# A change to a kernel

A Trainium2 kernel in Tile for eight cores. Each change is traced through the code before it is run; then its result is given, and at the end why.

## The inputs

From the reference program:

~~~python
kernel_name = 'mk_flamingo_gated_d1_seqx_r8_667950'
~~~

The reference program's inputs, by name, type and shape, before any split over the cores:

~~~text
x: bfloat16 [4, 256, 256]
ctx_512: bfloat16 [4, 256, 64]
g_xattn: bfloat16 [1]
g_ffn: bfloat16 [1]
L0_xattn_W_k: bfloat16 [64, 64]
L0_xattn_b_k: bfloat16 [64]
L0_xattn_ln_gamma: bfloat16 [256]
L0_xattn_ln_beta: bfloat16 [256]
L0_ffn_gate_w: bfloat16 [256, 8]
L0_ffn_gate_b: bfloat16 [8]
L0_ffn_w1: bfloat16 [8, 256, 1024]
L0_ffn_b1: bfloat16 [8, 1024]
L0_ffn_w2: bfloat16 [8, 1024, 256]
L0_ffn_b2: bfloat16 [8, 256]
~~~

## The kernel

This version passes the check below.

~~~python
from concourse import bass, mybir
F32 = mybir.dt.float32
BF16 = mybir.dt.bfloat16
ACT = mybir.ActivationFunctionType
ALU = mybir.AluOpType
AX = mybir.AxisListType
NB, S, D, F, E = 4, 256, 256, 1024, 8
LE = 4
P = 128
def input_shard_spec():
    return {
        "x": (("core_a", "core_b"), None, None),
        "ctx_512": (("core_a", "core_b"), None, None),
        "L0_ffn_w1": ("hbm", None, None),
        "L0_ffn_b1": ("hbm", None),
        "L0_ffn_w2": ("hbm", None, None),
        "L0_ffn_b2": ("hbm", None),
    }
def kernel(tc, ins, outs):
    nc = tc.nc
    ins = {k: h[tuple(slice(None) for _ in h.shape)] for k, h in ins.items()}
    x_d, ctx_d = ins["x"], ins["ctx_512"]
    out = outs[0][:, :, :]
    v, a, g, pe = nc.vector, nc.scalar, nc.gpsimd, nc.tensor
    with (
        tc.sbuf_pool(name="const", bufs=1) as cp,
        tc.sbuf_pool(name="work", bufs=2) as wp,
        tc.psum_pool(name="ps", bufs=4) as psa,
        tc.psum_pool(name="po", bufs=4) as pso,
    ):
        x_sb = cp.tile([P, 2, D], BF16, name="x_sb")
        ctx_sb = cp.tile([P, 2, 64], BF16, name="ctx_sb")
        wk_sb = cp.tile([64, 64], BF16, name="wk_sb")
        gam = cp.tile([64, 256], BF16, name="gam")
        bet = cp.tile([P, 256], BF16, name="bet")
        gg = cp.tile([P, 2], BF16, name="gg")
        b1r = cp.tile([32, P], BF16, name="b1r")
        b2r = cp.tile([LE, D], BF16, name="b2r")
        gw = cp.tile([P, 2, E], BF16, name="gw")
        gb = cp.tile([1, E], BF16, name="gb")
        w1 = [cp.tile([P, 2, F], BF16, name=f"w1_{e}") for e in range(LE)]
        w2 = [cp.tile([P, 8, D], BF16, name=f"w2_{e}") for e in range(LE)]
        a.dma_start(out=ctx_sb[:], in_=ctx_d[0].rearrange("(t p) d -> p t d", p=P))
        nc.sync.dma_start(out=x_sb[:, 0, :], in_=x_d[0, 0:P, :])
        nc.sync.dma_start(out=x_sb[:, 1, :], in_=x_d[0, P:S, :])
        a.dma_start(out=wk_sb[:], in_=ins["L0_xattn_W_k"])
        nc.sync.dma_start(out=gam[:], in_=ins["L0_xattn_ln_gamma"].unsqueeze(0).broadcast_to([64, 256]))
        a.dma_start(out=bet[:], in_=ins["L0_xattn_ln_beta"].unsqueeze(0).broadcast_to([P, 256]))
        pid = g.partition_id()
        hb = pid % 2
        gwd = ins["L0_ffn_gate_w"].rearrange("(k p) e -> p k e", p=P)
        gbd = ins["L0_ffn_gate_b"].unsqueeze(0)
        g.dma_start(out=gw[:, :, 0:LE], in_=gwd[:, :, bass.ds(hb * LE, LE)])
        g.dma_start(out=gw[:, :, LE:E], in_=gwd[:, :, bass.ds(LE - hb * LE, LE)])
        g.dma_start(out=gb[:, 0:LE], in_=gbd[:, bass.ds(hb * LE, LE)])
        g.dma_start(out=gb[:, LE:E], in_=gbd[:, bass.ds(LE - hb * LE, LE)])
        g.dma_start(out=gg[:, 0:1], in_=ins["g_xattn"].unsqueeze(0).broadcast_to([P, 1]))
        g.dma_start(out=gg[:, 1:2], in_=ins["g_ffn"].unsqueeze(0).broadcast_to([P, 1]))
        g.dma_start(out=b1r[:], in_=ins["L0_ffn_b1"].rearrange("e (c p) -> (e c) p", p=P))
        g.dma_start(out=b2r[:], in_=ins["L0_ffn_b2"])
        for e in range(LE):
            nc.sync.dma_start(out=w1[e][:], in_=ins["L0_ffn_w1"][e].rearrange("(k p) f -> p k f", p=P))
            nc.sync.dma_start(out=w2[e][:], in_=ins["L0_ffn_w2"][e].rearrange("(c p) d -> p c d", p=P))
        ident = cp.tile([P, P], BF16, name="ident")
        g.memset(ident[:], 0.0)
        g.affine_select(out=ident[:], in_=ident[:], compare_op=ALU.not_equal, fill=1.0,
                        base=0, pattern=[[-1, P]], channel_multiplier=1)
        cen = cp.tile([P, 2, 256], BF16, name="cen")
        g.memset(cen[:], -1.0 / 256)
        for jt in range(2):
            g.affine_select(out=cen[:, jt, :], in_=cen[:, jt, :], compare_op=ALU.not_equal,
                            fill=255.0 / 256, base=jt * P, pattern=[[-1, 256]], channel_multiplier=1)
        ones = cp.tile([1, P], BF16, name="ones")
        v.memset(ones[:], 1.0)
        tg = cp.tile([P, 2], F32, name="tg")
        tg0 = cp.tile([P, 2], F32, name="tg0")
        eps = cp.tile([P, 1], F32, name="eps")
        v.memset(eps[:], 1e-5)
        a.preload_act_table_set("natural_log_exp_and_others")
        a.activation(tg0[:], gg[:], ACT.Exp, scale=2.0)
        v.tensor_scalar(tg0[:], tg0[:], 1.0, None, ALU.add)
        v.reciprocal(tg0[:], tg0[:])
        v.tensor_scalar(tg[:], tg0[:], -2.0, 1.0, ALU.mult, ALU.add)
        ctxc_ps = psa.tile([P, 2, 64], F32, name="ctxc_ps", tag="a")
        for jt in range(2):
            for k in range(2):
                pe.matmul(ctxc_ps[:, jt, :], cen[:, k, jt * P:(jt + 1) * P], ctx_sb[:, k, :], start=k == 0, stop=k == 1)
        ctxc = cp.tile([P, 2, 64], BF16, name="ctxc")
        a.copy(ctxc[:], ctxc_ps[:])
        cT_ps = psa.tile([64, 256], F32, name="cT_ps", tag="a")
        for k in range(2):
            pe.matmul(cT_ps[:], ctx_sb[:, k, :], cen[:, k, :], start=k == 0, stop=k == 1)
        cT = cp.tile([64, 256], BF16, name="cT")
        v.tensor_copy(cT[:], cT_ps[:])
        g_ps = psa.tile([64, 64], F32, name="g_ps", tag="a")
        pe.matmul(g_ps[:], wk_sb[:], wk_sb[:], start=True, stop=True)
        gram = cp.tile([64, 64], BF16, name="gram")
        a.copy(gram[:], g_ps[:])
        t_ps = psa.tile([64, 256], F32, name="t_ps", tag="a")
        pe.matmul(t_ps[:], gram[:], cT[:], start=True, stop=True)
        t2 = cp.tile([64, 2, 256], BF16, name="t2")
        a.copy(t2[:, 0, :], t_ps[:])
        v.tensor_tensor(t2[:, 1, :], t_ps[:], gam[:], ALU.mult)
        b1_ps = psa.tile([P, 32], BF16, name="b1_ps", tag="a")
        pe.transpose(b1_ps[:], b1r[:], ident[:32, :32])
        b1 = cp.tile([P, 32], F32, name="b1")
        a.copy(b1[:], b1_ps[:])
        hT = cp.tile([P, 2, S], BF16, name="hT")
        acc = [cp.tile([P, D], F32, name=f"acc{t}") for t in range(2)]
        comb = [cp.tile([P, E], F32, name=f"comb{t}") for t in range(2)]
        for t in range(2):
            xt = x_sb[:, t, :]
            xT_ps = psa.tile([P, 2, P], BF16, name="xT_ps", tag="a")
            for jt in range(2):
                pe.transpose(xT_ps[:, jt, :], x_sb[:, t, jt * P:(jt + 1) * P], ident[:])
            xT = wp.tile([P, 2, P], BF16, name="xT")
            v.tensor_copy(xT[:], xT_ps[:])
            st = wp.tile([P, 6], F32, name="st")
            mv = wp.tile([P, 2], F32, name="mv")
            v.bn_stats(st[:], xt)
            v.bn_aggr(mv[:], st[:])
            epx = wp.tile([P, 1], F32, name="epx")
            v.tensor_scalar(epx[:], mv[:, 1:2], 1e-5, 256e-6, ALU.add, ALU.mult)
            o_ps = psa.tile([64, P], F32, name="o_ps", tag="a")
            for jt in range(2):
                pe.matmul(o_ps[:], ctxc[:, jt, :], xT[:, jt, :], start=jt == 0, stop=jt == 1)
            oT = wp.tile([64, P], BF16, name="oT")
            a.copy(oT[:], o_ps[:])
            z_ps = pso.tile([P, 2, 256], F32, name="z_ps", tag="o")
            pe.matmul(z_ps[:], oT[:], t2[:], start=True, stop=True)
            sz = wp.tile([P, 6], F32, name="sz")
            mz = wp.tile([P, 2], F32, name="mz")
            v.bn_stats(sz[:], z_ps[:, 0, :])
            v.bn_aggr(mz[:], sz[:])
            rs = wp.tile([P, 1], F32, name="rs")
            a.activation(rs[:], mz[:, 1:2], ACT.Ln, bias=epx[:])
            a.activation(rs[:], rs[:], ACT.Exp, scale=-0.5)
            u = wp.tile([P, 256], F32, name="u")
            v.scalar_tensor_tensor(u[:], z_ps[:, 1, :], rs[:], bet[:], ALU.mult, ALU.add)
            nm = wp.tile([P, 1], F32, name="nm")
            v.tensor_reduce(nm[:], u[:], AX.X, ALU.max, negate=True)
            ex = wp.tile([P, 256], F32, name="ex")
            sm = wp.tile([P, 1], F32, name="sm")
            a.activation(ex[:], u[:], ACT.Exp, bias=nm[:], accum_out=sm[:])
            v.reciprocal(sm[:], sm[:])
            v.tensor_scalar(sm[:], sm[:], tg[:, 0:1], None, ALU.mult)
            x1 = wp.tile([P, 256], F32, name="x1")
            v.scalar_tensor_tensor(x1[:], ex[:], sm[:], xt, ALU.mult, ALU.add)
            s1 = wp.tile([P, 6], F32, name="s1")
            m1 = wp.tile([P, 2], F32, name="m1")
            v.bn_stats(s1[:], x1[:])
            v.bn_aggr(m1[:], s1[:])
            r1 = wp.tile([P, 1], F32, name="r1")
            a.activation(r1[:], m1[:, 1:2], ACT.Ln, bias=eps[:])
            a.activation(r1[:], r1[:], ACT.Exp, scale=-0.5)
            h = wp.tile([P, 256], BF16, name="h")
            v.tensor_scalar(h[:], x1[:], m1[:, 0:1], r1[:], ALU.subtract, ALU.mult)
            hT_ps = psa.tile([P, 2, P], BF16, name="hT_ps", tag="a")
            for k in range(2):
                pe.transpose(hT_ps[:, k, :], h[:, k * P:(k + 1) * P], ident[:])
            v.tensor_copy(hT[:, :, t * P:(t + 1) * P], hT_ps[:])
            l_ps = psa.tile([P, E], F32, name="l_ps", tag="a")
            for k in range(2):
                pe.matmul(l_ps[:], hT[:, k, t * P:(t + 1) * P], gw[:, k, :], start=k == 0, stop=False)
            pe.matmul(l_ps[:], ones[:], gb[:], start=False, stop=True)
            lg = wp.tile([P, E], F32, name="lg")
            v.tensor_copy(lg[:], l_ps[:])
            mx = wp.tile([P, 8], F32, name="mx")
            v.max(mx[:], lg[:])
            nh = wp.tile([P, 1], F32, name="nh")
            v.tensor_scalar(nh[:], mx[:, 0:1], mx[:, 1:2], -0.5, ALU.add, ALU.mult)
            th = wp.tile([P, E], F32, name="th")
            a.activation(th[:], lg[:], ACT.Tanh, bias=nh[:])
            hf = wp.tile([P, 1], F32, name="hf")
            v.tensor_scalar(hf[:], tg[:, 1:2], 0.5, None, ALU.mult)
            v.tensor_scalar(th[:], th[:], 1.0, hf[:], ALU.add, ALU.mult)
            v.scalar_tensor_tensor(comb[t][:], lg[:], mx[:, 1:2], th[:], ALU.is_ge, ALU.mult)
            cb = wp.tile([P, LE], BF16, name="cb")
            v.tensor_copy(cb[:], comb[t][:, 0:LE])
            cb_ps = psa.tile([LE, P], BF16, name="cb_ps", tag="a")
            pe.transpose(cb_ps[:], cb[:], ident[:])
            cbT = wp.tile([LE, P], BF16, name="cbT")
            a.copy(cbT[:], cb_ps[:])
            bb_ps = pso.tile([P, D], F32, name="bb_ps", tag="o")
            pe.matmul(bb_ps[:], cbT[:], b2r[:], start=True, stop=True)
            v.scalar_tensor_tensor(acc[t][:], x1[:], 0.5, bb_ps[:], ALU.mult, ALU.add)
        y = [cp.tile([P, D], BF16, name=f"y{t}") for t in range(2)]
        hid = [cp.tile([P, 8, S], BF16, name=f"hid{e}") for e in range(LE)]
        def up(e):
            for c2 in range(4):
                ph = psa.tile([P, 2, S], F32, name="ph", tag="a")
                for c in range(2):
                    ft = c2 * 2 + c
                    for k in range(2):
                        pe.matmul(ph[:, c, :], w1[e][:, k, ft * P:(ft + 1) * P], hT[:, k, :], start=k == 0, stop=k == 1)
                    a.activation(hid[e][:, ft, :], ph[:, c, :], ACT.Gelu_apprx_tanh, bias=b1[:, e * 8 + ft:e * 8 + ft + 1])
        def down(e):
            for t in range(2):
                po = pso.tile([P, D], F32, name="po", tag="o")
                for ft in range(8):
                    pe.matmul(po[:], hid[e][:, ft, t * P:(t + 1) * P], w2[e][:, ft, :], start=ft == 0, stop=ft == 7)
                dst = acc[t] if e < LE - 1 else y[t]
                v.scalar_tensor_tensor(dst[:], po[:], comb[t][:, e:e + 1], acc[t][:], ALU.mult, ALU.add)
        up(0)
        for e in range(1, LE):
            up(e)
            down(e - 1)
        down(LE - 1)
        every = [cp.tile([P, 8, D], BF16, name=f"every{t}") for t in range(2)]
        fin = [cp.tile([P, 4, D], BF16, name=f"fin{t}") for t in range(2)]
        with tc.collective(replica_groups=[list(range(8))], shared_outs=[every[0][:], every[1][:]], sems=2) as cc:
            for t in range(2):
                cc.remote_dma_broadcast_einops(every[t][:], y[t][:], remote_sem=cc.sems[t], repeat="R p f -> S p R f")
            for t in range(2):
                cc.wait_inc(cc.sems[t], 16, acquire=[every[t][:]])
        for t in range(2):
            ev = every[t][:].rearrange("p (b h) d -> p b h d", h=2)
            v.tensor_tensor(fin[t][:], ev[:, :, 0, :], ev[:, :, 1, :], ALU.add)
            nc.sync.dma_start(out=out[:, t * P:(t + 1) * P, :].rearrange("b p d -> p b d"), in_=fin[t][:])
~~~

## The check

Each version is built for the chip and then run in the instruction-level simulator with its race detector on. The run must end, and the outputs must be finite and agree with the reference within bounds. A version can fail by a data race, a semaphore race, a deadlock, NaN or inf, wrong values, a read of memory that it has not written, or a refusal by the build. The simulator fills memory that was never written with NaN and refuses most reads of bytes that still belong to an earlier tile. Tile gives a tile its slot at its first write; tiles of one tag take their slots in the order in which the code first writes them, while other ready work may be reordered; a deadlock over slots is found when the kernel is built. The race detector takes semaphore waits and drains, with what follows from them, as order. Queue order serves between TensorE's matmuls and transposes, except in the row-tile case below; on another engine it does not order a compute instruction's write after an earlier compute instruction's read, whatever the distance. It also counts as data races, when nothing orders them, two engines on one PSUM bank and 32-partition quadrant, reads included; two matmuls from different row tiles of one tiling mode into one bank and quadrant; and two Pool instructions in which different Q7 cores both read or both write the same 16 partitions, the cores being counted from each operand's start partition. A wait on an engine's compute instruction covers its earlier compute instructions. Most reads of SBUF or PSUM bytes last written under another tensor's name are refused, padding included.

## Change 1, to the kernel above

~~~diff
--- before.py
+++ after.py
@@ -1,9 +1,12 @@
+import ml_dtypes
+import numpy as np
 from concourse import bass, mybir
 F32 = mybir.dt.float32
 BF16 = mybir.dt.bfloat16
 ACT = mybir.ActivationFunctionType
 ALU = mybir.AluOpType
 AX = mybir.AxisListType
+ENG = mybir.EngineType
 NB, S, D, F, E = 4, 256, 256, 1024, 8
 LE = 4
 P = 128
@@ -21,17 +24,21 @@
     ins = {k: h[tuple(slice(None) for _ in h.shape)] for k, h in ins.items()}
     x_d, ctx_d = ins["x"], ins["ctx_512"]
     out = outs[0][:, :, :]
-    v, a, g, pe = nc.vector, nc.scalar, nc.gpsimd, nc.tensor
+    v, a, g, pe, sp = nc.vector, nc.scalar, nc.gpsimd, nc.tensor, nc.sync
+    ident_d = nc.inline_tensor(np.eye(P, dtype=ml_dtypes.bfloat16), name="ident_const")
     with (
         tc.sbuf_pool(name="const", bufs=1) as cp,
         tc.sbuf_pool(name="work", bufs=2) as wp,
         tc.psum_pool(name="ps", bufs=4) as psa,
-        tc.psum_pool(name="po", bufs=4) as pso,
+        tc.psum_pool(name="po", bufs=3) as pso,
+        tc.psum_pool(name="pw", bufs=1) as psw,
+        tc.manual_schedule(engines={ENG.PE, ENG.Activation, ENG.DVE, ENG.SP, ENG.Pool}),
     ):
         x_sb = cp.tile([P, 2, D], BF16, name="x_sb")
         ctx_sb = cp.tile([P, 2, 64], BF16, name="ctx_sb")
         wk_sb = cp.tile([64, 64], BF16, name="wk_sb")
-        gam = cp.tile([64, 256], BF16, name="gam")
+        ident = cp.tile([P, P], BF16, name="ident")
+        gam = cp.tile([P, 256], BF16, name="gam")
         bet = cp.tile([P, 256], BF16, name="bet")
         gg = cp.tile([P, 2], BF16, name="gg")
         b1r = cp.tile([32, P], BF16, name="b1r")
@@ -40,12 +47,16 @@
         gb = cp.tile([1, E], BF16, name="gb")
         w1 = [cp.tile([P, 2, F], BF16, name=f"w1_{e}") for e in range(LE)]
         w2 = [cp.tile([P, 8, D], BF16, name=f"w2_{e}") for e in range(LE)]
-        a.dma_start(out=ctx_sb[:], in_=ctx_d[0].rearrange("(t p) d -> p t d", p=P))
-        nc.sync.dma_start(out=x_sb[:, 0, :], in_=x_d[0, 0:P, :])
-        nc.sync.dma_start(out=x_sb[:, 1, :], in_=x_d[0, P:S, :])
-        a.dma_start(out=wk_sb[:], in_=ins["L0_xattn_W_k"])
-        nc.sync.dma_start(out=gam[:], in_=ins["L0_xattn_ln_gamma"].unsqueeze(0).broadcast_to([64, 256]))
-        a.dma_start(out=bet[:], in_=ins["L0_xattn_ln_beta"].unsqueeze(0).broadcast_to([P, 256]))
+        sp.dma_start(out=ctx_sb[:], in_=ctx_d[0].rearrange("(t p) d -> p t d", p=P))
+        sp.dma_start(out=wk_sb[:], in_=ins["L0_xattn_W_k"])
+        sp.dma_start(out=ident[:], in_=ident_d[:, :])
+        sp.dma_start(out=x_sb[:, 0, :], in_=x_d[0, 0:P, :])
+        sp.dma_start(out=x_sb[:, 1, :], in_=x_d[0, P:S, :])
+        sp.dma_start(out=gam[:], in_=ins["L0_xattn_ln_gamma"].unsqueeze(0).broadcast_to([P, 256]))
+        sp.dma_start(out=bet[:], in_=ins["L0_xattn_ln_beta"].unsqueeze(0).broadcast_to([P, 256]))
+        g.dma_start(out=gg[:, 0:1], in_=ins["g_xattn"].unsqueeze(0).broadcast_to([P, 1]))
+        g.dma_start(out=gg[:, 1:2], in_=ins["g_ffn"].unsqueeze(0).broadcast_to([P, 1]))
+        g.dma_start(out=b1r[:], in_=ins["L0_ffn_b1"].rearrange("e (c p) -> (e c) p", p=P))
         pid = g.partition_id()
         hb = pid % 2
         gwd = ins["L0_ffn_gate_w"].rearrange("(k p) e -> p k e", p=P)
@@ -54,158 +65,200 @@
         g.dma_start(out=gw[:, :, LE:E], in_=gwd[:, :, bass.ds(LE - hb * LE, LE)])
         g.dma_start(out=gb[:, 0:LE], in_=gbd[:, bass.ds(hb * LE, LE)])
         g.dma_start(out=gb[:, LE:E], in_=gbd[:, bass.ds(LE - hb * LE, LE)])
-        g.dma_start(out=gg[:, 0:1], in_=ins["g_xattn"].unsqueeze(0).broadcast_to([P, 1]))
-        g.dma_start(out=gg[:, 1:2], in_=ins["g_ffn"].unsqueeze(0).broadcast_to([P, 1]))
-        g.dma_start(out=b1r[:], in_=ins["L0_ffn_b1"].rearrange("e (c p) -> (e c) p", p=P))
         g.dma_start(out=b2r[:], in_=ins["L0_ffn_b2"])
         for e in range(LE):
-            nc.sync.dma_start(out=w1[e][:], in_=ins["L0_ffn_w1"][e].rearrange("(k p) f -> p k f", p=P))
-            nc.sync.dma_start(out=w2[e][:], in_=ins["L0_ffn_w2"][e].rearrange("(c p) d -> p c d", p=P))
-        ident = cp.tile([P, P], BF16, name="ident")
-        g.memset(ident[:], 0.0)
-        g.affine_select(out=ident[:], in_=ident[:], compare_op=ALU.not_equal, fill=1.0,
-                        base=0, pattern=[[-1, P]], channel_multiplier=1)
-        cen = cp.tile([P, 2, 256], BF16, name="cen")
-        g.memset(cen[:], -1.0 / 256)
-        for jt in range(2):
-            g.affine_select(out=cen[:, jt, :], in_=cen[:, jt, :], compare_op=ALU.not_equal,
-                            fill=255.0 / 256, base=jt * P, pattern=[[-1, 256]], channel_multiplier=1)
+            sp.dma_start(out=w1[e][:], in_=ins["L0_ffn_w1"][e].rearrange("(k p) f -> p k f", p=P))
+            sp.dma_start(out=w2[e][:], in_=ins["L0_ffn_w2"][e].rearrange("(c p) d -> p c d", p=P))
+        a.preload_act_table_set("natural_log_exp_and_others")
+        negj = cp.tile([P, 256], BF16, name="negj")
+        v.memset(negj[:], -1.0 / 256)
         ones = cp.tile([1, P], BF16, name="ones")
         v.memset(ones[:], 1.0)
+        eps = cp.tile([P, 1], F32, name="eps")
+        v.memset(eps[:], 1e-5)
+        warm_ps = psw.tile([P, 256], F32, name="warm_ps")
+        def warm(n):
+            for _ in range(n):
+                pe.matmul(warm_ps[:], negj[:, 0:P], negj[:], start=True, stop=True)
+        warm(8)
+        ctxm_ps = psa.tile([P, 64], F32, name="ctxm_ps", tag="a")
+        for k in range(2):
+            pe.matmul(ctxm_ps[:], negj[:, 0:P], ctx_sb[:, k, :], start=k == 0, stop=k == 1)
+        cT_ps = psa.tile([64, 256], F32, name="cT_ps", tag="a")
+        for k in range(2):
+            pe.matmul(cT_ps[:], ctx_sb[:, k, :], negj[:], start=k == 0, stop=False)
+        g_ps = pso.tile([64, 64], F32, name="g_ps", tag="o")
+        pe.matmul(g_ps[:], wk_sb[:], wk_sb[:], start=True, stop=True)
+        for k in range(2):
+            pe.matmul(cT_ps[:, k * P:(k + 1) * P], ctx_sb[:, k, :], ident[:], start=False, stop=k == 1)
+        ctxc = cp.tile([P, 2, 64], BF16, name="ctxc")
+        v.tensor_tensor(ctxc[:], ctx_sb[:], ctxm_ps[:].unsqueeze(1).broadcast_to([P, 2, 64]), ALU.add)
+        gram = cp.tile([64, 64], BF16, name="gram")
+        a.copy(gram[:], g_ps[:])
+        cT = cp.tile([64, 256], BF16, name="cT")
+        v.tensor_copy(cT[:], cT_ps[:])
+        xT_ps, xT, o_ps, oT, z_ps = [], [], [], [], []
+        for t in range(2):
+            xT_ps.append(psa.tile([P, 2, P], BF16, name=f"xT_ps{t}", tag="a"))
+            xT.append(cp.tile([P, 2, P], BF16, name=f"xT{t}"))
+            oT.append(cp.tile([64, P], BF16, name=f"oT{t}"))
+        mv = cp.tile([P, 2, 2], F32, name="mv")
+        st = cp.tile([P, 2, 6], F32, name="st")
+        epx = cp.tile([P, 2], F32, name="epx")
+        def x_transposes(t):
+            for jt in range(2):
+                pe.transpose(xT_ps[t][:, jt, :], x_sb[:, t, jt * P:(jt + 1) * P], ident[:])
+        def x_stats(t):
+            v.bn_stats(st[:, t, :], x_sb[:, t, :])
+            v.bn_aggr(mv[:, t, :], st[:, t, :])
+            v.tensor_scalar(epx[:, t:t + 1], mv[:, t, 1:2], 1e-5, 256e-6, ALU.add, ALU.mult)
+        def o_mm(t):
+            o_ps.append(psa.tile([64, P], F32, name=f"o_ps{t}", tag="a"))
+            for jt in range(2):
+                pe.matmul(o_ps[t][:], ctxc[:, jt, :], xT[t][:, jt, :], start=jt == 0, stop=jt == 1)
+        t_ps = pso.tile([64, 256], F32, name="t_ps", tag="o")
+        t2 = cp.tile([64, 2, 256], BF16, name="t2")
+        x_transposes(0)
+        pe.matmul(t_ps[:], gram[:], cT[:], start=True, stop=True)
+        a.copy(xT[0][:], xT_ps[0][:])
+        x_transposes(1)
+        v.bn_stats(st[:, 0, :], x_sb[:, 0, :])
+        v.tensor_tensor(t2[:, 1, :], t_ps[:], gam[0:64, :], ALU.mult)
+        a.copy(t2[:, 0, :], t_ps[:])
+        o_mm(0)
+        v.tensor_copy(oT[0][:], o_ps[0][:])
+        a.copy(xT[1][:], xT_ps[1][:])
+        o_mm(1)
+        for t in range(2):
+            z_ps.append(pso.tile([P, 2, 256], F32, name=f"z_ps{t}", tag="o"))
+        pe.matmul(z_ps[0][:], oT[0][:], t2[:], start=True, stop=True)
+        v.bn_aggr(mv[:, 0, :], st[:, 0, :])
+        v.tensor_copy(oT[1][:], o_ps[1][:])
+        v.tensor_scalar(epx[:, 0:1], mv[:, 0, 1:2], 1e-5, 256e-6, ALU.add, ALU.mult)
+        pe.matmul(z_ps[1][:], oT[1][:], t2[:], start=True, stop=True)
+        x_stats(1)
+        b1_ps = psa.tile([P, 32], BF16, name="b1_ps", tag="a")
+        pe.transpose(b1_ps[:], b1r[:], ident[:32, :32])
+        b1 = cp.tile([P, 32], F32, name="b1")
+        warm(30)
+        def col(name):
+            return [cp.tile([P, 1], F32, name=f"{name}{t}") for t in range(2)]
+        def wide(name, dt=F32):
+            return [cp.tile([P, 256], dt, name=f"{name}{t}") for t in range(2)]
+        sz, rs, nmx, sm, s1, r1 = (col(n) for n in ("sz", "rs", "nmx", "sm", "s1", "r1"))
+        u, ex, x1, h = wide("u"), wide("ex"), wide("x1"), wide("h", BF16)
+        junk = cp.tile([P, 256], F32, name="junk")
         tg = cp.tile([P, 2], F32, name="tg")
         tg0 = cp.tile([P, 2], F32, name="tg0")
-        eps = cp.tile([P, 1], F32, name="eps")
-        v.memset(eps[:], 1e-5)
-        a.preload_act_table_set("natural_log_exp_and_others")
+        tgn = cp.tile([P, 1], F32, name="tgn")
+        nm1 = cp.tile([P, 2], F32, name="nm1")
+        for t in range(2):
+            a.activation(junk[:], z_ps[t][:, 0, :], ACT.Square, accum_out=sz[t][:])
+            a.activation(rs[t][:], sz[t][:], ACT.Ln, scale=1.0 / 256, bias=epx[:, t:t + 1])
+            a.activation(rs[t][:], rs[t][:], ACT.Exp, scale=-0.5)
         a.activation(tg0[:], gg[:], ACT.Exp, scale=2.0)
+        a.copy(b1[:], b1_ps[:])
+        for t in range(2):
+            v.scalar_tensor_tensor(u[t][:], z_ps[t][:, 1, :], rs[t][:], bet[:], ALU.mult, ALU.add)
+            v.tensor_reduce(nmx[t][:], u[t][:], AX.X, ALU.max, negate=True)
+            a.activation(ex[t][:], u[t][:], ACT.Exp, bias=nmx[t][:], accum_out=sm[t][:])
         v.tensor_scalar(tg0[:], tg0[:], 1.0, None, ALU.add)
         v.reciprocal(tg0[:], tg0[:])
         v.tensor_scalar(tg[:], tg0[:], -2.0, 1.0, ALU.mult, ALU.add)
-        ctxc_ps = psa.tile([P, 2, 64], F32, name="ctxc_ps", tag="a")
-        for jt in range(2):
+        v.tensor_scalar(tgn[:], tg[:, 0:1], 1.0 / 256, None, ALU.mult)
+        v.tensor_scalar(nm1[:], mv[:, :, 0], tgn[:], -1.0, ALU.add, ALU.mult)
+        for t in range(2):
+            v.reciprocal(sm[t][:], sm[t][:])
+            v.tensor_scalar(sm[t][:], sm[t][:], tg[:, 0:1], None, ALU.mult)
+            v.scalar_tensor_tensor(x1[t][:], ex[t][:], sm[t][:], x_sb[:, t, :], ALU.mult, ALU.add)
+            a.activation(junk[:], x1[t][:], ACT.Square, bias=nm1[:, t:t + 1], accum_out=s1[t][:])
+            a.activation(r1[t][:], s1[t][:], ACT.Ln, scale=1.0 / 256, bias=eps[:])
+            a.activation(r1[t][:], r1[t][:], ACT.Exp, scale=-0.5)
+        a.preload_act_table_set("gelu_apprx_tanh_and_others")
+        hT = cp.tile([P, 2, S], BF16, name="hT")
+        def h_tile(t):
+            v.tensor_scalar(h[t][:], x1[t][:], nm1[:, t:t + 1], r1[t][:], ALU.add, ALU.mult)
+            hT_ps = pso.tile([P, 2, P], BF16, name=f"hT_ps{t}", tag="o")
             for k in range(2):
-                pe.matmul(ctxc_ps[:, jt, :], cen[:, k, jt * P:(jt + 1) * P], ctx_sb[:, k, :], start=k == 0, stop=k == 1)
-        ctxc = cp.tile([P, 2, 64], BF16, name="ctxc")
-        a.copy(ctxc[:], ctxc_ps[:])
-        cT_ps = psa.tile([64, 256], F32, name="cT_ps", tag="a")
-        for k in range(2):
-            pe.matmul(cT_ps[:], ctx_sb[:, k, :], cen[:, k, :], start=k == 0, stop=k == 1)
-        cT = cp.tile([64, 256], BF16, name="cT")
-        v.tensor_copy(cT[:], cT_ps[:])
-        g_ps = psa.tile([64, 64], F32, name="g_ps", tag="a")
-        pe.matmul(g_ps[:], wk_sb[:], wk_sb[:], start=True, stop=True)
-        gram = cp.tile([64, 64], BF16, name="gram")
-        a.copy(gram[:], g_ps[:])
-        t_ps = psa.tile([64, 256], F32, name="t_ps", tag="a")
-        pe.matmul(t_ps[:], gram[:], cT[:], start=True, stop=True)
-        t2 = cp.tile([64, 2, 256], BF16, name="t2")
-        a.copy(t2[:, 0, :], t_ps[:])
-        v.tensor_tensor(t2[:, 1, :], t_ps[:], gam[:], ALU.mult)
-        b1_ps = psa.tile([P, 32], BF16, name="b1_ps", tag="a")
-        pe.transpose(b1_ps[:], b1r[:], ident[:32, :32])
-        b1 = cp.tile([P, 32], F32, name="b1")
-        a.copy(b1[:], b1_ps[:])
-        hT = cp.tile([P, 2, S], BF16, name="hT")
-        acc = [cp.tile([P, D], F32, name=f"acc{t}") for t in range(2)]
-        comb = [cp.tile([P, E], F32, name=f"comb{t}") for t in range(2)]
-        for t in range(2):
-            xt = x_sb[:, t, :]
-            xT_ps = psa.tile([P, 2, P], BF16, name="xT_ps", tag="a")
-            for jt in range(2):
-                pe.transpose(xT_ps[:, jt, :], x_sb[:, t, jt * P:(jt + 1) * P], ident[:])
-            xT = wp.tile([P, 2, P], BF16, name="xT")
-            v.tensor_copy(xT[:], xT_ps[:])
-            st = wp.tile([P, 6], F32, name="st")
-            mv = wp.tile([P, 2], F32, name="mv")
-            v.bn_stats(st[:], xt)
-            v.bn_aggr(mv[:], st[:])
-            epx = wp.tile([P, 1], F32, name="epx")
-            v.tensor_scalar(epx[:], mv[:, 1:2], 1e-5, 256e-6, ALU.add, ALU.mult)
-            o_ps = psa.tile([64, P], F32, name="o_ps", tag="a")
-            for jt in range(2):
-                pe.matmul(o_ps[:], ctxc[:, jt, :], xT[:, jt, :], start=jt == 0, stop=jt == 1)
-            oT = wp.tile([64, P], BF16, name="oT")
-            a.copy(oT[:], o_ps[:])
-            z_ps = pso.tile([P, 2, 256], F32, name="z_ps", tag="o")
-            pe.matmul(z_ps[:], oT[:], t2[:], start=True, stop=True)
-            sz = wp.tile([P, 6], F32, name="sz")
-            mz = wp.tile([P, 2], F32, name="mz")
-            v.bn_stats(sz[:], z_ps[:, 0, :])
-            v.bn_aggr(mz[:], sz[:])
-            rs = wp.tile([P, 1], F32, name="rs")
-            a.activation(rs[:], mz[:, 1:2], ACT.Ln, bias=epx[:])
-            a.activation(rs[:], rs[:], ACT.Exp, scale=-0.5)
-            u = wp.tile([P, 256], F32, name="u")
-            v.scalar_tensor_tensor(u[:], z_ps[:, 1, :], rs[:], bet[:], ALU.mult, ALU.add)
-            nm = wp.tile([P, 1], F32, name="nm")
-            v.tensor_reduce(nm[:], u[:], AX.X, ALU.max, negate=True)
-            ex = wp.tile([P, 256], F32, name="ex")
-            sm = wp.tile([P, 1], F32, name="sm")
-            a.activation(ex[:], u[:], ACT.Exp, bias=nm[:], accum_out=sm[:])
-            v.reciprocal(sm[:], sm[:])
-            v.tensor_scalar(sm[:], sm[:], tg[:, 0:1], None, ALU.mult)
-            x1 = wp.tile([P, 256], F32, name="x1")
-            v.scalar_tensor_tensor(x1[:], ex[:], sm[:], xt, ALU.mult, ALU.add)
-            s1 = wp.tile([P, 6], F32, name="s1")
-            m1 = wp.tile([P, 2], F32, name="m1")
-            v.bn_stats(s1[:], x1[:])
-            v.bn_aggr(m1[:], s1[:])
-            r1 = wp.tile([P, 1], F32, name="r1")
-            a.activation(r1[:], m1[:, 1:2], ACT.Ln, bias=eps[:])
-            a.activation(r1[:], r1[:], ACT.Exp, scale=-0.5)
-            h = wp.tile([P, 256], BF16, name="h")
-            v.tensor_scalar(h[:], x1[:], m1[:, 0:1], r1[:], ALU.subtract, ALU.mult)
-            hT_ps = psa.tile([P, 2, P], BF16, name="hT_ps", tag="a")
+                pe.transpose(hT_ps[:, k, :], h[t][:, k * P:(k + 1) * P], ident[:])
+            v.tensor_copy(hT[:, :, t * P:(t + 1) * P], hT_ps[:])
+        acc = wide("acc")
+        y = wide("y", BF16)
+        hid = [cp.tile([P, 8, S], BF16, name=f"hid{e}") for e in range(LE)]
+        def up_mm(ph, e, ft, t0, n):
             for k in range(2):
-                pe.transpose(hT_ps[:, k, :], h[:, k * P:(k + 1) * P], ident[:])
-            v.tensor_copy(hT[:, :, t * P:(t + 1) * P], hT_ps[:])
-            l_ps = psa.tile([P, E], F32, name="l_ps", tag="a")
-            for k in range(2):
-                pe.matmul(l_ps[:], hT[:, k, t * P:(t + 1) * P], gw[:, k, :], start=k == 0, stop=False)
-            pe.matmul(l_ps[:], ones[:], gb[:], start=False, stop=True)
-            lg = wp.tile([P, E], F32, name="lg")
-            v.tensor_copy(lg[:], l_ps[:])
-            mx = wp.tile([P, 8], F32, name="mx")
-            v.max(mx[:], lg[:])
-            nh = wp.tile([P, 1], F32, name="nh")
-            v.tensor_scalar(nh[:], mx[:, 0:1], mx[:, 1:2], -0.5, ALU.add, ALU.mult)
-            th = wp.tile([P, E], F32, name="th")
-            a.activation(th[:], lg[:], ACT.Tanh, bias=nh[:])
-            hf = wp.tile([P, 1], F32, name="hf")
-            v.tensor_scalar(hf[:], tg[:, 1:2], 0.5, None, ALU.mult)
-            v.tensor_scalar(th[:], th[:], 1.0, hf[:], ALU.add, ALU.mult)
-            v.scalar_tensor_tensor(comb[t][:], lg[:], mx[:, 1:2], th[:], ALU.is_ge, ALU.mult)
-            cb = wp.tile([P, LE], BF16, name="cb")
-            v.tensor_copy(cb[:], comb[t][:, 0:LE])
-            cb_ps = psa.tile([LE, P], BF16, name="cb_ps", tag="a")
-            pe.transpose(cb_ps[:], cb[:], ident[:])
-            cbT = wp.tile([LE, P], BF16, name="cbT")
-            a.copy(cbT[:], cb_ps[:])
-            bb_ps = pso.tile([P, D], F32, name="bb_ps", tag="o")
-            pe.matmul(bb_ps[:], cbT[:], b2r[:], start=True, stop=True)
-            v.scalar_tensor_tensor(acc[t][:], x1[:], 0.5, bb_ps[:], ALU.mult, ALU.add)
-        y = [cp.tile([P, D], BF16, name=f"y{t}") for t in range(2)]
-        hid = [cp.tile([P, 8, S], BF16, name=f"hid{e}") for e in range(LE)]
-        def up(e):
+                pe.matmul(ph, w1[e][:, k, ft * P:(ft + 1) * P], hT[:, k, t0:t0 + n], start=k == 0, stop=k == 1)
+        def gelu(e, ft, ph):
+            a.activation(hid[e][:, ft, :], ph, ACT.Gelu_apprx_tanh, bias=b1[:, e * 8 + ft:e * 8 + ft + 1])
+        def up(e, between=None):
             for c2 in range(4):
                 ph = psa.tile([P, 2, S], F32, name="ph", tag="a")
                 for c in range(2):
                     ft = c2 * 2 + c
+                    up_mm(ph[:, c, :], e, ft, 0, S)
+                    gelu(e, ft, ph[:, c, :])
+                if between is not None and c2 == 1:
+                    between()
+        def down(e, t):
+            po = pso.tile([P, D], F32, name="po", tag="o")
+            for ft in range(8):
+                pe.matmul(po[:], hid[e][:, ft, t * P:(t + 1) * P], w2[e][:, ft, :], start=ft == 0, stop=ft == 7)
+            dst = acc[t] if e < LE - 1 else y[t]
+            v.scalar_tensor_tensor(dst[:], po[:], comb[:, t, e:e + 1], acc[t][:], ALU.mult, ALU.add)
+        h_tile(0)
+        ph0 = [psa.tile([P, 2, S], F32, name="ph", tag="a") for _ in range(4)]
+        for ft in range(8):
+            up_mm(ph0[ft // 2][:, ft % 2, 0:P], 0, ft, 0, P)
+        h_tile(1)
+        l_ps = pso.tile([P, 2, E], F32, name="l_ps", tag="o")
+        for ft in range(8):
+            up_mm(ph0[ft // 2][:, ft % 2, P:S], 0, ft, P, P)
+            if ft == 1:
+                for t in range(2):
                     for k in range(2):
-                        pe.matmul(ph[:, c, :], w1[e][:, k, ft * P:(ft + 1) * P], hT[:, k, :], start=k == 0, stop=k == 1)
-                    a.activation(hid[e][:, ft, :], ph[:, c, :], ACT.Gelu_apprx_tanh, bias=b1[:, e * 8 + ft:e * 8 + ft + 1])
-        def down(e):
+                        pe.matmul(l_ps[:, t, :], hT[:, k, t * P:(t + 1) * P], gw[:, k, :], start=k == 0, stop=False)
+                    pe.matmul(l_ps[:, t, :], ones[:], gb[:], start=False, stop=True)
+        mx = cp.tile([P, 2, 8], F32, name="mx")
+        hs = cp.tile([P, 2], F32, name="hs")
+        th = cp.tile([P, 2, E], F32, name="th")
+        ge = cp.tile([P, 2, E], F32, name="ge")
+        comb = cp.tile([P, 2, E], F32, name="comb")
+        hf = cp.tile([P, 1], F32, name="hf")
+        cb = cp.tile([P, 2, LE], BF16, name="cb")
+        cbT = cp.tile([LE, 2, P], BF16, name="cbT")
+        v.tensor_scalar(hf[:], tg[:, 1:2], 0.5, None, ALU.mult)
+        for t in range(2):
+            v.max(mx[:, t, :], l_ps[:, t, :])
+        v.tensor_tensor(hs[:], mx[:, :, 0], mx[:, :, 1], ALU.add)
+        v.scalar_tensor_tensor(th[:], hs[:].unsqueeze(2).broadcast_to([P, 2, E]), -0.5, l_ps[:], ALU.mult, ALU.add)
+        v.tensor_tensor(ge[:], l_ps[:], mx[:, :, 1:2].broadcast_to([P, 2, E]), ALU.is_ge)
+        for ft in range(4):
+            gelu(0, ft, ph0[ft // 2][:, ft % 2, :])
+        a.activation(th[:], th[:], ACT.Tanh)
+        for ft in range(4, 8):
+            gelu(0, ft, ph0[ft // 2][:, ft % 2, :])
+        v.tensor_scalar(th[:], th[:], 1.0, hf[:], ALU.add, ALU.mult)
+        v.tensor_tensor(comb[:], th[:], ge[:], ALU.mult)
+        v.tensor_copy(cb[:], comb[:, :, 0:LE])
+        def gate_t():
+            cb_ps = pso.tile([LE, 2, P], BF16, name="cb_ps", tag="o")
             for t in range(2):
-                po = pso.tile([P, D], F32, name="po", tag="o")
-                for ft in range(8):
-                    pe.matmul(po[:], hid[e][:, ft, t * P:(t + 1) * P], w2[e][:, ft, :], start=ft == 0, stop=ft == 7)
-                dst = acc[t] if e < LE - 1 else y[t]
-                v.scalar_tensor_tensor(dst[:], po[:], comb[t][:, e:e + 1], acc[t][:], ALU.mult, ALU.add)
-        up(0)
-        for e in range(1, LE):
-            up(e)
-            down(e - 1)
-        down(LE - 1)
+                pe.transpose(cb_ps[:, t, :], cb[:, t, :], ident[:])
+            v.tensor_copy(cbT[:], cb_ps[:])
+        up(1, gate_t)
+        for t in range(2):
+            bb_ps = pso.tile([P, D], F32, name="bb_ps", tag="o")
+            pe.matmul(bb_ps[:], cbT[:, t, :], b2r[:], start=True, stop=True)
+            v.scalar_tensor_tensor(acc[t][:], x1[t][:], 0.5, bb_ps[:], ALU.mult, ALU.add)
+        down(0, 0)
+        down(0, 1)
+        up(2)
+        down(1, 0)
+        up(3)
+        down(1, 1)
+        for t in range(2):
+            down(2, t)
+            down(3, t)
         every = [cp.tile([P, 8, D], BF16, name=f"every{t}") for t in range(2)]
         fin = [cp.tile([P, 4, D], BF16, name=f"fin{t}") for t in range(2)]
         with tc.collective(replica_groups=[list(range(8))], shared_outs=[every[0][:], every[1][:]], sems=2) as cc:
@@ -216,4 +269,4 @@
         for t in range(2):
             ev = every[t][:].rearrange("p (b h) d -> p b h d", h=2)
             v.tensor_tensor(fin[t][:], ev[:, :, 0, :], ev[:, :, 1, :], ALU.add)
-            nc.sync.dma_start(out=out[:, t * P:(t + 1) * P, :].rearrange("b p d -> p b d"), in_=fin[t][:])
+            sp.dma_start(out=out[:, t * P:(t + 1) * P, :].rearrange("b p d -> p b d"), in_=fin[t][:])
~~~

### Trace

1. The hunks, in order.
- Imports, `ENG`, `sp`, and `ident_d`, a DRAM constant identity.
- Pools: `ps` 4, `po` 4 → 3, new `pw` 1. `manual_schedule` covers five engines.
- `ident` arrives by DMA; `gam` grows to 128 partitions. Input DMAs move to `sp`; three `g` DMAs move earlier.
- `cen` goes; `negj` (-1/256), `warm_ps`, `ctxm_ps`, and `cT_ps` with added identity matmuls come in.
- The per-`t` loop is unrolled by phase; `col` and `wide` tiles replace the `work` tiles. Variances come from Square with `accum_out`, and the mean `nm1` from a formula.
- Gating is batched: `l_ps`, `mx`, `hs`, `th`, `ge`, `comb` `[P,2,E]`, `cb`, `cbT`.
- Expert 0's up is split in halves in `ph0`; `down` takes `(e, t)` in a new order. The output DMA moves to `sp`.

2. PSUM space. The tags hold 4 + 3 + 1 = 8 banks. The largest tiles, `z_ps` and `ph`, are 2*256*4 = 2048 bytes, one bank. `warm_ps` is 1 KiB, padded to a bank. Eight banks exist, so the sum fits exactly. The added SBUF tiles are a few KiB per partition beside about 60 KiB of weights, `hid` and outputs.

3. Tag "a" slots. First writes run ctxm, cT, xT0, xT1 (four slots), then o0, o1, b1, ph0[0..3].
- o0 needs ctxm freed: the `ctxc` add on DVE, ahead of everything that needs o0. o1 needs cT freed: `v.tensor_copy(cT[:], cT_ps[:])`.
- b1 needs xT0 freed by `a.copy(xT[0][:], ...)`; ph0[0] needs xT1, ph0[1] o0, ph0[2] o1.
- ph0[3] needs `a.copy(b1[:], b1_ps[:])`, which stands on ACT before the first `ex`, and no later PE work feeds it.
- `up(1)` trip 0 takes ph0[0] after gelu(0,0) and gelu(0,1); trip 3 takes ph0[3] after gelu(0,7).
No cycle arises here.

4. Tag "o" slots, now three: g, t, z0, then z1 after `gram`'s copy. hT0 takes t's after both `t2` writes; hT1 takes z0's after Square and `u[0]`; l_ps takes z1's after `u[1]`. cb_ps takes hT0's, bb0 hT1's, bb1 l_ps's, whose readers `mx`, `th` and `ge` come earlier on DVE. Does `gate_t` inside `up(1)` block? PE waits for `cb`, which needs Tanh, which ACT issues after four gelus of expert 0, all fed by earlier PE work. Later `po` tiles each wait on a DVE read three allocations back. The smaller count holds.

5. Fixed queue orders, first phase. PE: xT0, t, xT1, o0, o1, z0, z1, b1. ACT: gram, xT0, t2 half 0, xT1. DVE: ctxc, cT, bn_stats, t2 half 1, oT0, bn_aggr, oT1. t needs gram and cT; o0 needs ctxc and xT0; o1 needs xT1; z0 needs oT0 and both t2 halves; oT1 needs o1, which PE issues before z0. Each wait points at a line printed earlier, so no loop closes.

6. Centering values. `cT_ps` begins with k=0 start over all 256 columns, k=1 adds, giving minus the mean in each column; then `ctx_sb[:, k, :]` against `ident` adds the transposed block at columns k*128 to k*128+127. The bits are set there and no start intervenes in that bank (`g_ps` lies in the other pool), so these add. Is it harmful that the first half ends with `stop=False`? The Trainium skill's PSUM page says `last_mm` behaves as 0x0, with no observable effect. `ctxc` is ctx plus the broadcast minus mean, one PSUM input on DVE: legal and equal to the former product with `cen`.

7. Variance of z. Before, bn_stats on z half 0; now `sz`/256 through Ln's scale plus `epx`. Is the mean zero? `cT` is centered along its 256 columns and the gram product acts on rows, so z's row mean is zero up to bf16 rounding. The old `u` already omitted that mean. The values agree closely.

8. Mean of x1. x1 = x + tg*softmax, and softmax over 256 columns has mean 1/256, so the mean is mean(x) + tg/256. `nm1` is (mv mean + `tgn`)*-1, with `mv[:, :, 0]` shaped [P,2] to match `nm1`. Square adds `nm1` as bias, and `h` uses add where it used subtract: the signs match. Both rows of `mv` are written, t=0 by the split bn_aggr and t=1 by `x_stats(1)`. `tg` is made from `tg0` before `tgn` reads it.

9. Gate values. `th` = -0.5*(m0+m1) + logits, then Tanh without bias, equal to the old bias form. (th+1)*hf times `ge` equals the old `comb`. DVE operands: `th` reads SBUF `hs` with PSUM `l_ps`; `ge` reads PSUM `l_ps` with SBUF `mx`. One PSUM tensor each, within the limit. Tanh follows a preload of a gelu set whose contents are not listed; the ScalarE page says the back end inserts a load before every activation that needs one, so a missing entry costs a reload.

10. Split up of expert 0. In bank ph0[0], ft=0 columns 0-127 with k=0 start and k=1 finish before ft=1 starts; a start clears bits over the bank, not data. The P:S halves start later, when no sum is open. `l_ps` runs t=0's three matmuls (k=0, k=1, bias), then t=1's: each finishes before the next start. Reading data whose bits were cleared is reading kept data. `hT` columns P:S come from `h_tile(1)`, ahead of their use.

11. Could two engines meet in a bank? ACT's first gelu on ph0[0] is traced after both halves are written, and Tile's bank tracker orders it after them. `t_ps` is read by DVE, then ACT; `z_ps` by ACT Square, then DVE through `rs`; same-bank pairs of engines are serialized. `warm_ps` is written by TensorE alone, full rows, and never read.

12. Down order. For t=0: e=0, 1, 2, 3; for t=1: e=0, 1, 2, 3. `acc[t]` is set from bb before `down(0, t)`, and `y[t]` is written only at e=3. `hid[1]` is complete before `down(1,0)`, `hid[2]` and `hid[3]` before theirs. `comb[:, t, e:e+1]` matches the `cb` columns 0-3.

13. Other new accesses. `junk` is rewritten only by ACT and never read. `cb_ps` is bf16, matching `cb`; each transpose writes [4,128], an even run at 256-byte offsets. `gam[0:64, :]` starts in quadrant 0 beside `t_ps`. The three moved `g` DMAs only fill `gg` and `b1r`, with Tile's waits before the reads. The collective's body is unchanged and follows both `y` writes. How `manual_schedule` treats its ready signals is not shown.

14. Weighing. No fault follows from the printed lines. The riskiest new access is the three-slot "o" tag under a fixed order, closed by `a.copy(gram[:], g_ps[:])` before z1 and by the early `l_ps` reads before bb1. Next comes the half-closed `cT_ps` sum, closed by the meaning of the stop flag. The forecast is that the check will be passed, with some doubt left for the unseen scheduling mode.

Verdict before the run: it passes the check (chance of passing: 82 in 100).

### Result

The version passed the check.

## Why change 1 passed

A near version read memory that it had not written, or went out of bounds:

~~~text
concourse.bass_interp.WorkerFailure: Worker process crashed during simulation: 1 (exit code 1), 2 (exit code 1), 3 (exit code 1), 4 (exit code 1), 5 (exit code 1), 6 (exit code 1), 7 (exit code 1), 8 (exit code 1)
Worker 1 raised RuntimeError: Attempt to read data for sbuf tensor oT1_192 (id: 34) accessed memory that's uninitialized
(The other workers' errors are in this exception's `raised`, and on stderr.)
~~~

From that version to this one:

~~~diff
--- before.py
+++ after.py
@@ -130,10 +130,11 @@
         a.copy(xT[1][:], xT_ps[1][:])
         o_mm(1)
+        for t in range(2):
+            z_ps.append(pso.tile([P, 2, 256], F32, name=f"z_ps{t}", tag="o"))
+        pe.matmul(z_ps[0][:], oT[0][:], t2[:], start=True, stop=True)
         v.bn_aggr(mv[:, 0, :], st[:, 0, :])
+        v.tensor_copy(oT[1][:], o_ps[1][:])
         v.tensor_scalar(epx[:, 0:1], mv[:, 0, 1:2], 1e-5, 256e-6, ALU.add, ALU.mult)
-        for t in range(2):
-            z_ps.append(pso.tile([P, 2, 256], F32, name=f"z_ps{t}", tag="o"))
-            pe.matmul(z_ps[t][:], oT[t][:], t2[:], start=True, stop=True)
-        v.tensor_copy(oT[1][:], o_ps[1][:])
+        pe.matmul(z_ps[1][:], oT[1][:], t2[:], start=True, stop=True)
         x_stats(1)
         b1_ps = psa.tile([P, 32], BF16, name="b1_ps", tag="a")
~~~

The easiest place to break is the hand-unrolled order around `oT[1]`. The tile has one writer, `v.tensor_copy(oT[1][:], o_ps[1][:])`, and one reader, `pe.matmul(z_ps[1][:], oT[1][:], t2[:], start=True, stop=True)`. Dependencies come from the access history in the order of the code. The copy stands above the matmul, so the matmul gets a read-after-write wait on DVE. No circle results: `o_mm(1)` precedes both `z_ps` matmuls on PE, and `z_ps[0]` needs only `oT[0]` and `t2`.

In the near version a loop issued both `z_ps` matmuls, and the copy followed it. The second trip then read `oT[1]` with no earlier write to wait for; the later copy could only be ordered after that read. The message names this tensor, `oT1_192`, as uninitialized. The message does not name the instruction, but the matmul is the tile's only reader. The fix splits the loop and puts the copy between the two matmuls.

The deciding rule is that a producer must be written above its consumer. It comes from how dependencies are tracked, with the message confirming the unwritten read.

On a chip. No chip run of this version is shown, and a pass in the simulator leaves that open.

The trace in hindsight. Step 5 came nearest to deciding it: it lists `oT1` on DVE and z0, z1 on PE, and says `oT1` needs `o1`, issued before z0. It does not state that z1 reads `oT[1]` after the copy. Step 14 ranked the three-slot "o" tag as the riskiest access, while the near version failed on the order of `oT[1]`, so the reasons close that risk only partly. The pass settles, for the simulator, the doubt in steps 13 and 14 about the unseen manual scheduling mode, and step 6's half-closed `cT_ps` sum.

To carry over. When a per-tile loop is unrolled into hand-ordered phases, check for each tile that its writing line stands above every reading line, each trip of a remaining loop included.
